# A change to a kernel

A Trainium2 kernel in Tile. Each change is traced through the code before it is run; then its result is given, and at the end why.

## The inputs

The reference program's inputs, by name, type and shape:

~~~text
L0_attn_x: float32 [2, 2048, 256]
L0_attn_ln_gamma: float32 [256]
L0_attn_ln_beta: float32 [256]
L0_attn_W_in: float32 [1024, 256]
L0_attn_conv_w: float32 [512, 1, 4]
L0_attn_conv_b: float32 [512]
L0_attn_W_out: float32 [256, 512]
L0_attn_A: float32 [16, 16]
L0_attn_Bm: float32 [16, 512]
L0_attn_Cm: float32 [16, 512]
L0_ffn_Wq: float32 [256, 512]
L0_ffn_bq: float32 [512]
L0_ffn_bn_gamma: float32 [64]
L0_ffn_bn_beta: float32 [64]
L0_ffn_sub_key0: float32 [32, 32]
L0_ffn_sub_key1: float32 [32, 32]
L0_ffn_expert_down: float32 [256, 256]
L0_ffn_expert_up: float32 [256, 256]
L1_attn_Wq: float32 [256, 256]
L1_attn_bq: float32 [256]
L1_attn_Wk: float32 [256, 256]
L1_attn_bk: float32 [256]
L1_attn_Wv: float32 [256, 256]
L1_attn_bv: float32 [256]
L1_attn_Wo: float32 [256, 256]
L1_attn_bo: float32 [256]
L1_ffn_gate_w: float32 [8, 256]
L1_ffn_gate_b: float32 [8]
L1_ffn_w1: float32 [8, 256, 1024]
L1_ffn_b1: float32 [8, 1024]
L1_ffn_w2: float32 [8, 1024, 256]
L1_ffn_b2: float32 [8, 256]
~~~

## The kernel

This version passes the check below. Parts that the changes do not touch are left out, as marked.

~~~python
from contextlib import ExitStack
import numpy as np
import concourse.bass as bass
import concourse.tile as tile
from concourse import mybir
from concourse._compat import with_exitstack
F32 = mybir.dt.float32
I32 = mybir.dt.int32
AF = mybir.ActivationFunctionType
ALU = mybir.AluOpType
AX = mybir.AxisListType
PSUM = bass.MemoryType.PSUM
DRAM = bass.MemoryType.DRAM
P = 128
B, L, D = 2, 2048, 256
T = B * L
NT = T // P
SW = 512
NST = T // SW
TPS = SW // P
SPB = L // SW
EPS = 1e-5
DI, DS, DC = 512, 16, 4
NI = DI // P
TAU = 4
NBLK = SW // TAU
PERIOD = 68.0
PLAN = dict(
# ... lines 29 to 41 left out
    largest=((67.04, 66.16, 66.17, 66.10), (79.84, 84.11, 84.91, 83.34), (87.86, 88.97, 88.20, 91.73), (116.10, 119.26, 117.05, 115.66)),
# ... lines 43 to 46 left out
    products=((82.01, 79.31), (94.08, 92.53), (114.32, 113.41), (129.20, 128.99)),
    folded=(86.64, 102.13, 120.23, 145.37), pairs_turned=(87.99, 106.94, 122.90, 148.32),
    pairs_end=(104.52, 111.04, 127.74, 150.11), up=(115.81, 155.35), up_end=(119.07, 155.73), scales=159.19,
# ... lines 50 to 55 stand in the diff
NOROW = 1.0 * 2 ** 20
NPC = 2
PH, PQ, PK = 8, 64, 32
PE_N = 256
SENT = -5.0
GONE = -1e30
AH, HD = 16, 16
# ... lines 63 to 68 stand in the diff
PP_GAMMA, PP_BETA, PP_CW, PP_CB, PP_BQ, PP_BNG, PP_BNB, PP_RB, PP_QROW, PP_B1 = 0, 2, 4, 20, 24, 28, 29, 30, 34, 38
PP_N = PP_B1 + E * NF
M_ID, M_TRI, M_ONE, M_MASK, M_AVG, M_SEL = range(6)
@with_exitstack
def layers_kernel(
    ctx: ExitStack,
# ... lines 75 to 103 left out
):
    nc = tc.nc
    V, S, G, PE = nc.vector, nc.scalar, nc.gpsimd, nc.tensor
    keep = ctx.enter_context(tc.tile_pool(name="keep", bufs=1))
# ... lines 108 to 111 left out
    mats = keep.tile([P, 6, P], F32, name="mats")
# ... lines 113 to 116 left out
    for st in range(NST):
# ... lines 118 to 122 left out
    ident = mats[:, M_ID, :]
    def col(c, n=1):
        return pp[:, c:c + n]
    buf = dram.tile([E * CAP, RW], F32, name="buf")
    res = dram.tile([T, D], F32, name="res")
    res_t = res.rearrange("(t p) d -> p t d", p=P)
    def transposed(psum_pool, src, dc, tag="tp"):
        ps = psum_pool.tile([P, SW], F32, tag=tag, name="ps_tp")
        for k in range(TPS):
            PE.transpose(ps[:, k * P:(k + 1) * P], src[:, k, dc * P:(dc + 1) * P], ident)
# ... lines 133 to 167 stand in the diff
                ps2 = c0.enter_context(tc.tile_pool(name="s_p2", bufs=2, space=PSUM))
                an = wk.tile([DS, 10, DS], F32, name="an")
                at = wk.tile([DS, 10, DS], F32, name="at")
                wx_sb = wk.tile([P, NI, D], F32, name="wx_sb")
                bt_sb = wk.tile([P, NI, DS], F32, name="bt_sb")
                nc.scalar.dma_start(an[:, 0, :], a_nat)
                nc.scalar.dma_start(at[:, 0, :], a_tr)
                nc.scalar.dma_start(wx_sb, wx_nat.rearrange("(c p) d -> p c d", p=P))
                nc.scalar.dma_start(bt_sb, bm_tr.rearrange("(c p) s -> p c s", p=P))
                nc.scalar.dma_start(wq_sb, wq0.rearrange("(c p) e -> p c e", p=P))
                nc.scalar.dma_start(w_in_sb, w_in.rearrange("(c p) e -> p c e", p=P))
                G.memset(crep, 0.0)
                for i in range(TAU):
# ... lines 181 to 198 left out
                for i in range(2):
                    xg.append(wk.tile([P, TPS, D + 1], F32, name=f"xg{i}"))
# ... lines 201 to 262 left out
                    ps = ps1.tile([P, SW], F32, tag="mm", name="ps_mm")
# ... lines 264 to 272 left out
                    ps = ps1.tile([P, SW], F32, tag="mm", name="ps_mm")
# ... lines 274 to 292 left out
                kt = wk.tile([P, P], F32, name="kt")
                k2 = wk.tile([P, 1], F32, name="k2")
# ... lines 295 to 302 left out
                ps = ps1.tile([P, SW], F32, tag="mm", name="ps_mm")
# ... lines 304 to 308 left out
                ps = ps1.tile([P, SW], F32, tag="mm", name="ps_mm")
# ... lines 310 to 319 left out
                psm = ps1.tile([P, 2 * NI], F32, tag="st", name="ps_st")
# ... lines 321 to 340 left out
                ps = ps1.tile([P, 2 * NI], F32, tag="st", name="ps_st")
# ... lines 342 to 345 left out
                V.tensor_tensor(dev, dev, dev, ALU.mult)
                V.tensor_tensor(dev, dev, mq[:, NI:], ALU.add)
                V.tensor_reduce(acc1[:, 1:2], dev, AX.X, ALU.add)
                ps = ps1.tile([P, 2 * NI], F32, tag="st", name="ps_st")
                PE.matmul(ps[:, 0:1], mats[:, M_AVG, :], acc1[:, 1:2], start=True, stop=True)
                V.tensor_scalar(acc1[:, 2:3], ps[:, 0:1], EPS, None, ALU.add)
                G.tensor_tensor(acc1[:, 2:3], acc1[:, 2:3], nhalf[:, 0:1], ALU.pow)
                V.tensor_tensor(bn_a, acc1[:, 2:3], col(PP_BNG), ALU.mult)
                V.tensor_scalar(bn_b, col(PP_BQ, NI), mean, bn_a, ALU.subtract, ALU.mult)
                V.tensor_scalar(bn_b, bn_b, col(PP_BNB), None, ALU.add)
            for n in range(E * CAP * RW // (P * ZW)):
                nc.sync.dma_start(buf_z[n], zero)
# ... lines 358 to 363 stand in the diff
                sc2.append(wk.tile([P, NG16, PK + 4], F32, name=f"sc{i}"))
# ... lines 365 to 371 stand in the diff
            def at(t, f, *args):
                start = PLAN[f.__name__]
                for n in args:
                    start = start[n]
                plan.append((t + start, len(plan), f, args))
            def mamba(st, t0):
                b = st // SPB
                rows = xr[:, st * TPS:(st + 1) * TPS, :]
                h = {}
                def once(key, pool, shape, **kw):
                    if key not in h:
                        h[key] = pool.tile(shape, F32, **kw)
                    return h[key]
                def affine(dst, src, k, bias, scale):
# ... lines 386 to 408 stand in the diff
                            PE.matmul(
                                pv[g:g + 32, 0:NBLK], bw[:, dc, :], h["xn2T"][:, dc, i::TAU],
# ... lines 411 to 427 stand in the diff
                    xp = h["xp", m]
# ... lines 429 to 463 stand in the diff
                            ps[:DS, j * d:n], pw[:, 3 * r + j - 1, :], hx[:, 0:n - j * d],
                            start=(j == 1), stop=(j == js[-1]),
                        )
                def scan_added(r):
                    d, n, hx = 4 ** r, NBLK + 1, h["hx"]
                    V.tensor_tensor(hx[:, d:], hx[:, d:], h["sm"][:DS, d:n], ALU.add)
                    if r == 3:
# ... lines 471 to 477 stand in the diff
                    )
                def states_taken():
                    h["s"] = sx[st % 2]
                    for i in range(TAU):
                        g = 32 * (TAU - 1 - i)
                        V.tensor_copy(sx[st % 2][g:g + 32, :, i], h["sm"][g:g + 32, 0:NBLK])
# ... lines 484 to 493 stand in the diff
                def y_end(m):
                    xc = h["xc"][:, m, :]
                    V.tensor_tensor(xc, h["y", m], xc, ALU.add)
                def y_gate(m):
                    xc = h["xc"][:, m, :]
                    G.tensor_tensor(xc, xc, h["sz", m], ALU.mult)
# ... lines 500 to 506 stand in the diff
                            PE.matmul(
                                ps[:, k, :], h["xc"][:, m, c0:c0 + P], w_out_sb[:, m, :],
                                start=(m == 0), stop=(m == NI - 1),
                            )
                def out_end(n):
                    V.tensor_tensor(rows[:, 2 * n:2 * n + 2, :], rows[:, 2 * n:2 * n + 2, :], h["o", n], ALU.add)
                def part(f, *args):
                    at(t0, f, *args)
# ... lines 515 to 551 left out
            xnTs = {}
            def experts(st, t0):
                tok = slice(st * SW, (st + 1) * SW)
                rows = xr[:, st * TPS:(st + 1) * TPS, :]
                h = {}
                def once(key, pool, shape, **kw):
                    if key not in h:
                        h[key] = pool.tile(shape, F32, **kw)
                    return h[key]
                def queries(m):
                    ps = h["qps", m] = ps2.tile([P, SW], F32, tag="q", name="ps_q")
                    for dc in range(2):
                        PE.matmul(
                            ps, wq_sb[:, dc, m * P:(m + 1) * P], xnTs[st][:, dc, :], start=(dc == 0), stop=(dc == 1)
# ... lines 566 to 572 stand in the diff
                def norms():
                    ps = h["psn"] = ps2.tile([P, SW], F32, tag="q", name="ps_q")
# ... lines 575 to 581 stand in the diff
                    for k in range(TPS):
                        PE.transpose(ps[:, k, :], h["nt"][:, k * P:(k + 1) * P], ident)
# ... lines 584 to 590 left out
                def gelus(ec):
                    ps = h["gps", ec] = ps2.tile([P, SW], F32, tag="q", name="ps_q")
# ... lines 593 to 612 left out
                def largest(k, n):
                    m8 = once(("m8", k), wk, [P, NG16, 8], name="m8", bufs=2)
                    for g in range(4 * n, 4 * n + 4):
                        V.max(m8[:, g, :], sc2[k % 2][:, g, 0:PK])
# ... lines 617 to 667 left out
                    ps = h["pt", k] = ps2.tile([P, 2, P], F32, tag="q", name="ps_q")
# ... lines 669 to 677 left out
                    V.tensor_tensor(cT[:, :, (k % 2) * P:(k % 2 + 1) * P], h["pt", k], h["gl"][:, :, here], ALU.mult)
# ... lines 679 to 746 left out
                        tp = h["tp"] = wk.tile([P, TPS], F32, name="tp")
# ... lines 748 to 819 left out
                part(counted)
                part(placed, 0)
# ... lines 822 to 849 stand in the diff
            NU = len(units)
            scores_of = [(qb, kt) for qb in range(SPB) for kt in range(TPS * (qb + 1))]
            SPU = len(scores_of)
            n_all = NU * SPU
            largest_of = [None] * SPU
            for qb, n in enumerate((1, 17, 21, 29)):
                for r in range(TPS - 1):
                    largest_of[n + r] = (TPS * qb + TPS - 2 - r, qb)
            rest = iter(
# ... lines 859 to 906 stand in the diff
                for i, d in enumerate((qT, kT)):
                    d[u] = held[u % 3][i]
# ... lines 909 to 958 stand in the diff
                    V.scalar_tensor_tensor(to, ps[:, 0:P], col(PP_QROW + k), to, ALU.mult, ALU.add)
            def scores(n, j):
                u, (qb, kt) = n // SPU, scores_of[n % SPU]
                c0 = max(0, kt - TPS * qb) * P
                ps = bank([P, SW])
                r = slice(32 * j, 32 * j + 32)
                PE.matmul(
# ... lines 966 to 972 stand in the diff
                        out=p[:, c0:c0 + P], in_=p[:, c0:c0 + P], pattern=[[1, P]],
                        compare_op=ALU.is_ge, fill=0.0, base=0, channel_multiplier=-1,
                    )
            def weighted(n, half):
                u, (qb, kt) = n // SPU, scores_of[n % SPU]
                b, g, z = units[u]
# ... lines 979 to 1006 stand in the diff
                    ps[:, :, :, 0:HD],
                    rd.unsqueeze(3).to_broadcast([P, TPS, 4, HD]),
                    ALU.mult,
                )
            def turned(u, qb):
                b, g, z = units[u]
                ps = bank([P, SW])
                for k in range(TPS):
                    PE.transpose(
# ... lines 1016 to 1022 stand in the diff
                t0 = b * NKT + qb * TPS + 2 * h
# ... lines 1024 to 1030 stand in the diff
                if g == NG - 1 and h == 1:
                    t0 -= 2
                    nc.sync.dma_start(res_t[:, t0:t0 + TPS, :], xr[:, t0:t0 + TPS, :])
                    nc.sync.dma_start(out_t[:, t0:t0 + TPS, :], xr[:, t0:t0 + TPS, :])
# ... lines 1035 to 1064 stand in the diff
                        after(n0 + (10, 21, 33, 42)[qb], turned, u, qb)
                        after(n0 + (11, 23, 36, 43)[qb], added, u, qb, 0)
                        after(n0 + (13, 25, 37, 48)[qb], added, u, qb, 1)
# ... lines 1068 to 1082 stand in the diff
                        f(*args)
                assert not more and not pt and not av
    with ExitStack() as c4:
        wa = c4.enter_context(tc.tile_pool(name="e_a", bufs=2, reuse_waits="tile"))
        wp = c4.enter_context(tc.tile_pool(name="e_w", bufs=2, reuse_waits="tile"))
        wk = c4.enter_context(tc.tile_pool(name="e_k", bufs=2, reuse_waits="tile"))
        ps2 = c4.enter_context(tc.tile_pool(name="e_p", bufs=2, space=PSUM, reuse_waits="tile"))
# ... lines 1090 to 1111 left out
        for e in range(E):
# ... lines 1113 to 1116 left out
                    ps = ps2.tile([P, SW], F32, tag="tp", name="ps_tp")
# ... lines 1118 to 1121 left out
            for f in range(NF):
# ... lines 1123 to 1129 left out
                S.activation(
                    hT[:, f, :].rearrange("p (h n) -> p h n", h=2), ps[:, :, :HC], AF.Relu,
                    bias=col(PP_B1 + e * NF + f),
# ... lines 1133 to 1152 left out
    mats = np.zeros((P, 6, P), f)
# ... lines 1154 to 1165 left out
    tab = np.zeros((SPB, P, 3, SW), f)
# ... lines 1167 to 1174 left out
    mats, small, tab = _constants()
# ... lines 1176 to 1206 left out
        w_rope=np.concatenate(rope_w, axis=1),
        wv=_by_unit(i["L1_attn_Wv"]),
        bv=_by_unit(i["L1_attn_bv"]),
        wo=_by_unit(i["L1_attn_Wo"].T).T,
# ... lines 1211 to 1213 left out
        w1=i["L1_ffn_w1"],
        w2=i["L1_ffn_w2"],
# ... lines 1216 to 1219 left out
        c_tab=tab,
# ... lines 1221 to 1225 left out
    arrays, args = {}, {}
# ... lines 1227 to 1229 left out
        args[name] = nc.dram_tensor(f"in_{name}", a.shape, mybir.dt.from_np(a.dtype), kind="ExternalInput").ap()
# ... lines 1231 to 1235 left out
~~~

## The check

Each version is built for the chip and then run in the instruction-level simulator with its race detector on. The run must end, and the outputs must be finite and agree with the reference within bounds. A version can fail by a data race, a semaphore race, a deadlock, NaN or inf, wrong values, a read of memory that it has not written, or a refusal by the build. The simulator fills memory that was never written with NaN and refuses most reads of bytes that still belong to an earlier tile. Tile gives a tile its slot at its first write; tiles of one tag take their slots in the order in which the code first writes them, while other ready work may be reordered; a deadlock over slots is found when the kernel is built.

## Change 1, to the kernel above

~~~diff
--- before.py
+++ after.py
@@ -50,6 +50,19 @@
     normalised=(161.36, 163.08, 163.81, 162.95), normalised_turned=(164.08, 165.66),
     normalised_taken=(164.36, 168.81), with_bias=193.39, gates=169.82, chosen=174.53, chosen_exp=183.41,
     counted=204.01, placed=(208.91, 210.32), sent=(216.31, 220.22, 225.45, 225.75),
+    attention=80.0,
+    filled=(81.0, 81.1, 81.2, 81.3),
+    tables=(80.1, 80.2),
+    projected=((((90.00, 91.50), (93.00, 94.50)), ((104.00, 105.50), (107.00, 108.50))),),
+    rotated=((((91.00, 92.50), (94.00, 95.50)), ((105.00, 106.50), (108.00, 109.50))),),
+    rotated_out=(((93.50, 96.50), (107.50, 110.50)),),
+    fetched=(97.50, 111.50),
+    values_begun=(((99.00,),),),
+    values_taken=(((100.00,),),),
+    searched=((122.00, 122.90, 123.80, 124.70), (126.00, 126.90, 127.80, 128.70), (130.00, 130.90, 131.80, 132.70), (134.00, 134.90, 135.80, 136.70), (138.00, 138.90, 139.80, 140.70), (142.00, 142.90, 143.80, 144.70), (146.00, 146.90, 147.80, 148.70), (150.00, 150.90, 151.80, 152.70)),
+    searched_taken=((122.45, 123.35, 124.25, 125.15), (126.45, 127.35, 128.25, 129.15), (130.45, 131.35, 132.25, 133.15), (134.45, 135.35, 136.25, 137.15), (138.45, 139.35, 140.25, 141.15), (142.45, 143.35, 144.25, 145.15), (146.45, 147.35, 148.25, 149.15), (150.45, 151.35, 152.25, 153.15)),
+    into_begun=((138.10,),),
+    into_taken=((139.30,),),
 )
 ZW = 2064
 RW = D + 2
@@ -63,6 +76,10 @@
 NG = 2
 MASKED = -1e30
 LEAD = 20
+AHEAD = 8
+BEGUN = 2
+STEP = ("s3", "q0", "s1", "q2", "w0", "s2", "q1", "s0", "q3", "w1", "p0", "p1", "p2", "p3")
+LAST = ("s3", "s1", "s2", "s0", "w0", "w1")
 E, FF, CAP = 8, 1024, 640
 NF = FF // P
 NC = CAP // P
@@ -133,35 +150,36 @@
         return ps
     with tc.tile_pool(name="xt", bufs=1) as xt:
         xnT1 = xt.tile([P, 2, T], F32, name="xnT1")
-        with ExitStack() as c1:
+        with ExitStack() as c3, ExitStack() as c2, ExitStack() as c1:
             wp = c1.enter_context(tc.tile_pool(name="l0_w", bufs=1))
-            w_in_sb = wp.tile([P, 2, 2 * DI], F32, name="w_in_sb")
-            w_out_sb = wp.tile([P, NI, D], F32, name="w_out_sb")
-            wq_sb = wp.tile([P, 2, PH * PQ], F32, name="wq_sb")
-            down_sb = wp.tile([P, 2, PE_N], F32, name="down_sb")
+            mp = c2.enter_context(tc.tile_pool(name="l0_mw", bufs=1, side="right"))
+            w_in_sb = mp.tile([P, 2, 2 * DI], F32, name="w_in_sb")
+            w_out_sb = mp.tile([P, NI, D], F32, name="w_out_sb")
+            wq_sb = mp.tile([P, 2, PH * PQ], F32, name="wq_sb")
+            down_sb = mp.tile([P, 2, PE_N], F32, name="down_sb")
             up_sb = wp.tile([P, 2, D], F32, name="up_sb")
             gate_sb = wp.tile([P, 2, E], F32, name="gate_sb")
             gb = wp.tile([P, E], F32, name="gb")
             bo_b = wp.tile([P, D], F32, name="bo_b")
-            crep = wp.tile([P, DI], F32, name="crep")
-            bw = wp.tile([P, 2, 32], F32, name="bw")
-            lt = wp.tile([P, P], F32, name="lt")
-            tt = wp.tile([DS, TAU, 32], F32, name="tt")
-            pw = wp.tile([DS, 12, DS], F32, name="pw")
-            dg = wp.tile([P, NPC, DC, P], F32, name="dg")
+            crep = mp.tile([P, DI], F32, name="crep")
+            bw = mp.tile([P, 2, 32], F32, name="bw")
+            lt = mp.tile([P, P], F32, name="lt")
+            tt = mp.tile([DS, TAU, 32], F32, name="tt")
+            pw = mp.tile([DS, 12, DS], F32, name="pw")
+            dg = mp.tile([P, NPC, DC, P], F32, name="dg")
             kb = wp.tile([P, P], F32, name="kb")
             bn_a = wp.tile([P, 1], F32, name="bn_a")
             bn_b = wp.tile([P, NI], F32, name="bn_b")
             cnt = [wp.tile([P, TPS, E], F32, name=f"cnt{i}") for i in range(2)]
-            s1 = wp.tile([P, NT], F32, name="s1")
-            b1 = wp.tile([P, NT], F32, name="b1")
-            s1p = wp.tile([P, NT], F32, name="s1p")
-            s2 = wp.tile([P, NT], F32, name="s2")
-            b2n = wp.tile([P, NT], F32, name="b2n")
+            s1 = mp.tile([P, NT], F32, name="s1")
+            b1 = mp.tile([P, NT], F32, name="b1")
+            s1p = mp.tile([P, NT], F32, name="s1p")
+            s2 = mp.tile([P, NT], F32, name="s2")
+            b2n = mp.tile([P, NT], F32, name="b2n")
             halo, carry = [], []
             for b in range(B):
-                halo.append(wp.tile([P, NI, DC - 1], F32, name=f"halo{b}"))
-                carry.append(wp.tile([DS, 1], F32, name=f"carry{b}"))
+                halo.append(mp.tile([P, NI, DC - 1], F32, name=f"halo{b}"))
+                carry.append(mp.tile([DS, 1], F32, name=f"carry{b}"))
             with ExitStack() as c0:
                 wk = c0.enter_context(tc.tile_pool(name="s_k", bufs=1))
                 ps1 = c0.enter_context(tc.tile_pool(name="s_p1", bufs=1, space=PSUM))
@@ -358,6 +376,9 @@
             wk = c1.enter_context(tc.tile_pool(name="l0_k", bufs=1))
             ps1 = c1.enter_context(tc.tile_pool(name="l0_p1", bufs=1, space=PSUM))
             ps2 = c1.enter_context(tc.tile_pool(name="l0_p2", bufs=2, space=PSUM))
+            mk = c2.enter_context(tc.tile_pool(name="l0_mk", bufs=1, side="right"))
+            mp1 = c2.enter_context(tc.tile_pool(name="l0_mp1", bufs=1, space=PSUM, side="right"))
+            mp2 = c2.enter_context(tc.tile_pool(name="l0_mp2", bufs=2, space=PSUM, side="right"))
             NG16 = PH * 2
             sc2 = []
             for i in range(2):
@@ -365,7 +386,7 @@
                 G.memset(sc2[i], SENT)
             sx = []
             for i in range(2):
-                sx.append(wk.tile([P, NBLK, TAU], F32, name=f"sx{i}"))
+                sx.append(mk.tile([P, NBLK, TAU], F32, name=f"sx{i}"))
                 G.memset(sx[i], 0.0)
             ones32 = mats[:, M_SEL, 0:32]
             plan = []
@@ -386,23 +407,23 @@
                     t = st * TPS + k
                     S.activation(dst[:, k, :], src[:, k, :], AF.Identity, bias=bias[:, t:t + 1], scale=scale[:, t:t + 1])
                 def rows_twice(k):
-                    x = once("xn2", wk, [P, TPS, D], tag="xn", name="xn2")
+                    x = once("xn2", mk, [P, TPS, D], tag="xn", name="xn2")
                     affine(x, rows, k, b2n, s2)
                 def rows_twice_turned(dc):
                     h["tp"] = transposed(ps1, h["xn2"], dc)
                 def rows_twice_taken(dc):
                     S.activation(
-                        once("xn2T", wk, [P, 2, SW], name="xn2T")[:, dc, :], h["tp"], AF.Identity, bias=col(PP_BETA + dc), scale=col(PP_GAMMA + dc)
+                        once("xn2T", mk, [P, 2, SW], name="xn2T")[:, dc, :], h["tp"], AF.Identity, bias=col(PP_BETA + dc), scale=col(PP_GAMMA + dc)
                     )
                 def rows_once(k):
-                    affine(once("xn", wk, [P, TPS, D], tag="xn", name="xn"), rows, k, b1, s1)
+                    affine(once("xn", mk, [P, TPS, D], tag="xn", name="xn"), rows, k, b1, s1)
                 def rows_once_turned(dc):
                     h["tp"] = transposed(ps1, h["xn"], dc)
                 def rows_once_taken(dc):
-                    xnTs[st] = once("xnT", wk, [P, 2, SW], name="xnT")
+                    xnTs[st] = once("xnT", mk, [P, 2, SW], name="xnT")
                     S.copy(xnTs[st][:, dc, :], h["tp"])
                 def inputs():
-                    pv = h["pv"] = ps1.tile([P, SW], F32, tag="sm", name="ps_v")
+                    pv = h["pv"] = mp1.tile([P, SW], F32, tag="sm", name="ps_v")
                     for dc in range(2):
                         for i in range(TAU):
                             g = 32 * (TAU - 1 - i)
@@ -411,17 +432,17 @@
                                 start=(dc == 0), stop=(dc == 1),
                             )
                 def inputs_taken():
-                    h["v"] = wk.tile([P, NBLK], F32, name="v_sb")
+                    h["v"] = mk.tile([P, NBLK], F32, name="v_sb")
                     V.tensor_copy(h["v"], h["pv"][:, 0:NBLK])
                 def proj(m):
-                    ps = ps2.tile([P, SW], F32, tag="mm", name="ps_mm")
+                    ps = mp2.tile([P, SW], F32, tag="mm", name="ps_mm")
                     for dc in range(2):
                         PE.matmul(
                             ps, w_in_sb[:, dc, m * P:(m + 1) * P], h["xn2T"][:, dc], start=(dc == 0), stop=(dc == 1)
                         )
                     return ps
                 def x_part(m):
-                    xp = h["xp", m] = wk.tile([P, DC - 1 + SW], F32, name="xp", bufs=2)
+                    xp = h["xp", m] = mk.tile([P, DC - 1 + SW], F32, name="xp", bufs=2)
                     h["xps", m] = proj(m)
                     S.copy(xp[:, 0:DC - 1], halo[b][:, m, :])
                 def x_taken(m):
@@ -429,35 +450,35 @@
                     S.copy(xp[:, DC - 1:], h["xps", m])
                     S.copy(halo[b][:, m, :], xp[:, SW:])
                 def conv_pe(m):
-                    ps = h["cp", m] = ps1.tile([P, SW], F32, tag="y", name="ps_c")
+                    ps = h["cp", m] = mp1.tile([P, SW], F32, tag="y", name="ps_c")
                     xp = h["xp", m]
                     for k in range(DC):
                         PE.matmul(ps, dg[:, m, k, :], xp[:, k:k + SW], start=(k == 0), stop=(k == DC - 1))
                 def conv_pe_gate(m):
-                    xc = once("xc", wk, [P, NI, SW], name="xc")
+                    xc = once("xc", mk, [P, NI, SW], name="xc")
                     S.activation(xc[:, m, :], h["cp", m], AF.Silu, bias=col(PP_CB + m))
                 def conv_dve(m, k):
                     w = PP_CW + DC * m
                     xp = h["xp", m]
                     if k == 0:
-                        acc = h["acc", m] = ps1.tile([P, SW], F32, tag="y", name="ps_c")
+                        acc = h["acc", m] = mp1.tile([P, SW], F32, tag="y", name="ps_c")
                         V.tensor_scalar(acc, xp[:, DC - 1:], col(w + DC - 1), col(PP_CB + m), ALU.mult, ALU.add)
                     else:
                         acc = h["acc", m]
                         V.scalar_tensor_tensor(acc, xp[:, k - 1:k - 1 + SW], col(w + k - 1), acc, ALU.mult, ALU.add)
                 def conv_dve_gate(m):
-                    xc = once("xc", wk, [P, NI, SW], name="xc")
+                    xc = once("xc", mk, [P, NI, SW], name="xc")
                     S.activation(xc[:, m, :], h["acc", m], AF.Silu)
                 def ends():
-                    h["sm"] = ps1.tile([P, SW], F32, tag="sm", name="ps_e")
+                    h["sm"] = mp1.tile([P, SW], F32, tag="sm", name="ps_e")
                     PE.matmul(h["sm"][:DS, 0:NBLK], lt[:, 0:DS], h["v"], start=True, stop=True)
                 def ends_taken():
-                    hx = h["hx"] = wk.tile([DS, NBLK + 1], F32, name="hx")
+                    hx = h["hx"] = mk.tile([DS, NBLK + 1], F32, name="hx")
                     V.tensor_copy(hx[:, 0:1], carry[b])
                     V.tensor_copy(hx[:, 1:], h["sm"][:DS, 0:NBLK])
                 def scan_round(r):
                     d, n, hx = 4 ** r, NBLK + 1, h["hx"]
-                    ps = h["sm"] = ps1.tile([P, SW], F32, tag="sm", name="ps_h")
+                    ps = h["sm"] = mp1.tile([P, SW], F32, tag="sm", name="ps_h")
                     js = [j for j in (1, 2, 3) if j * d < n]
                     for j in js:
                         PE.matmul(
@@ -471,7 +492,7 @@
                         V.tensor_copy(carry[b], hx[:, NBLK:])
                 def states():
                     hx = h["hx"]
-                    ps = h["sm"] = ps1.tile([P, SW], F32, tag="sm", name="ps_s")
+                    ps = h["sm"] = mp1.tile([P, SW], F32, tag="sm", name="ps_s")
                     PE.matmul(ps[:, 0:NBLK], lt, h["v"], start=True, stop=False)
                     PE.matmul(
                         ps[:, 0:NBLK], tt.rearrange("p a b -> p (a b)"), hx[:, 0:NBLK], start=False, stop=True
@@ -484,10 +505,10 @@
                 def z_part(m):
                     h["zps", m] = proj(NI + m)
                 def z_gate(m):
-                    h["sz", m] = wk.tile([P, SW], F32, name="sz", bufs=2)
+                    h["sz", m] = mk.tile([P, SW], F32, name="sz", bufs=2)
                     S.activation(h["sz", m], h["zps", m], AF.Sigmoid)
                 def y_part(m):
-                    ps = h["y", m] = ps1.tile([P, SW], F32, tag="y", name="ps_y")
+                    ps = h["y", m] = mp1.tile([P, SW], F32, tag="y", name="ps_y")
                     PE.matmul(
                         ps, crep[:, m * P:(m + 1) * P], h["s"].rearrange("p k i -> p (k i)"), start=True, stop=True
                     )
@@ -500,7 +521,7 @@
                 def rows_sum(k):
                     affine(rows, rows, k, b1, s1p)
                 def out(n):
-                    ps = h["o", n] = ps2.tile([P, 2, D], F32, tag="mm", name="ps_o")
+                    ps = h["o", n] = mp2.tile([P, 2, D], F32, tag="mm", name="ps_o")
                     for k in range(2):
                         c0 = (2 * n + k) * P
                         for m in range(NI):
@@ -566,7 +587,7 @@
                         )
                 def queries_taken(m):
                     ps = h["qps", m]
-                    h["sq", m] = wk.tile([P, SW], F32, name="sq", bufs=4)
+                    h["sq", m] = mk.tile([P, SW], F32, name="sq", bufs=4)
                     S.activation(h["sq", m], ps, AF.Square, bias=bn_b[:, m:m + 1], scale=bn_a)
                     qn = once("qn", wk, [P, NI, SW], name="qn", bufs=2)
                     S.activation(qn[:, m, :], ps, AF.Identity, bias=bn_b[:, m:m + 1], scale=bn_a)
@@ -575,7 +596,7 @@
                     for m in range(NI):
                         PE.matmul(ps[32 * m:32 * m + 32, :], ones32, h.pop(("sq", m)), start=True, stop=True)
                 def norms_root():
-                    h["nt"] = wk.tile([P, SW], F32, name="nt")
+                    h["nt"] = mk.tile([P, SW], F32, name="nt")
                     S.activation(h["nt"], h["psn"], AF.Sqrt)
                 def norms_turned():
                     ps = h["psn"] = ps1.tile([P, TPS, P], F32, tag="ms", name="ps_ms")
@@ -822,28 +843,6 @@
                 part(placed, 1)
                 for k in range(TPS):
                     part(sent, k)
-            for st in range(NST):
-                mamba(st, st * PERIOD)
-                experts(st, st * PERIOD)
-            ET = mybir.EngineType
-            with tc.manual_schedule(engines={ET.PE, ET.DVE, ET.Activation, ET.Pool}):
-                for t, n, f, args in sorted(plan, key=lambda p: p[:2]):
-                    f(*args)
-        with ExitStack() as c3:
-            wp = c3.enter_context(tc.tile_pool(name="a_w", bufs=1))
-            wk = c3.enter_context(tc.tile_pool(name="a_k", bufs=1))
-            ps_m = c3.enter_context(tc.tile_pool(name="a_m", bufs=7, space=PSUM))
-            ps1 = c3.enter_context(tc.tile_pool(name="a_1", bufs=1, space=PSUM))
-            wr_sb = wp.tile([P, 2, 4, P], F32, name="wr_sb")
-            wv_sb = wp.tile([P, 2, D], F32, name="wv_sb")
-            wo_sb = wp.tile([P, NG, D], F32, name="wo_sb")
-            bv_b = wp.tile([P, D], F32, name="bv_b")
-            nc.sync.dma_start(
-                wr_sb.rearrange("p c k m -> p c (k m)"), w_rope.rearrange("(c p) m -> p c m", p=P)
-            )
-            nc.sync.dma_start(wv_sb, wv.rearrange("(c p) m -> p c m", p=P))
-            nc.sync.dma_start(bv_b, bv.partition_broadcast(P))
-            nc.sync.dma_start(wo_sb, wo.rearrange("(g p) m -> p g m", p=P))
             NKT = L // P
             VW = 8 * (HD + 1) + 15
             units = [(b, g, z) for b in range(B) for g in range(NG) for z in range(2)]
@@ -859,48 +858,93 @@
                 [(TPS * qb + r, kc) for qb in range(SPB) for r in range(TPS) for kc in range(qb + (r == TPS - 1))]
             )
             largest_of = [c or next(rest) for c in largest_of]
+            first_of = [(TPS * qb + r, kc) for qb in range(SPB) for r in range(TPS) for kc in range(qb + 1)]
             qT, kT, mx, left, av, pt = {}, {}, {}, {}, {}, {}
-            av_sb, ctx_sb, cT, rope = {}, {}, {}, {}
+            av_sb, ctx_sb, cT, rope, a = {}, {}, {}, {}, {}
             def bank(shape):
-                return ps_m.tile(shape, F32, tag="p1", name="ps_p1")
+                n = a["banks"]
+                a["banks"] += 1
+                pool = "m" if "m2" not in a or n % 7 < 3 else "m2"
+                return a[pool].tile(shape, F32, tag="p1", name="ps_p1")
             qk_d = dram.tile([B, 2, 2, P, L], F32, name="qk_d")
-            held = [[wp.tile([P, L], F32, name=f"{rows}{n}") for rows in ("qT", "kT")] for n in range(3)]
+            held, vas = {}, {}
+            def attention():
+                c2.close()
+                w = a["w"] = c3.enter_context(tc.tile_pool(name="a_w", bufs=1, side="right", reuse_waits="tile"))
+                a["k"] = c3.enter_context(tc.tile_pool(name="a_k", bufs=1, side="right", reuse_waits="tile"))
+                a["m"] = c3.enter_context(tc.tile_pool(name="a_m", bufs=3, space=PSUM, side="right", reuse_waits="tile"))
+                a["1"] = c3.enter_context(tc.tile_pool(name="a_1", bufs=1, space=PSUM, side="right", reuse_waits="tile"))
+                a["banks"] = 0
+                a["wr"] = w.tile([P, 2, 4, P], F32, name="wr_sb")
+                a["wv"] = w.tile([P, 2, D], F32, name="wv_sb")
+                a["bv"] = w.tile([P, D], F32, name="bv_b")
+                a["mask"] = w.tile([P, SW], F32, name="mask_w")
+                a["pads"] = [w.tile([P, P], F32, name=f"mpad{i}") for i in range(2)]
+                held[0] = [w.tile([P, L], F32, name=f"{rows}0") for rows in ("qT", "kT")]
+                vas[0] = w.tile([P, NKT, VW], F32, name="va0")
+                nc.sync.dma_start(
+                    a["wr"].rearrange("p c k m -> p c (k m)"), w_rope.rearrange("(c p) m -> p c m", p=P)
+                )
+                nc.sync.dma_start(a["wv"], wv.rearrange("(c p) m -> p c m", p=P))
+                nc.sync.dma_start(a["bv"], bv.partition_broadcast(P))
+            def filled(n):
+                if n < 2:
+                    G.memset(held[0][n], float(n))
+                elif n == 2:
+                    for m in a["pads"]:
+                        G.memset(m, 0.0)
+                    G.memset(a["mask"], 0.0)
+                    G.tensor_copy(a["mask"][:, SW - P:], mats[:, M_MASK, :])
+                else:
+                    G.memset(vas[0], 1.0)
+            def attention_rest():
+                w = a["w2"] = c3.enter_context(tc.tile_pool(name="a_w2", bufs=1, reuse_waits="tile"))
+                a["k2"] = c3.enter_context(tc.tile_pool(name="a_k2", bufs=1, reuse_waits="tile"))
+                a["m2"] = c3.enter_context(tc.tile_pool(name="a_m2", bufs=4, space=PSUM, reuse_waits="tile"))
+                a["banks"] = 0
+                a["wo"] = w.tile([P, NG, D], F32, name="wo_sb")
+                nc.sync.dma_start(a["wo"], wo.rearrange("(g p) m -> p g m", p=P))
+                for n in (1, 2):
+                    held[n] = [w.tile([P, L], F32, name=f"{rows}{n}") for rows in ("qT", "kT")]
+                vas[1] = w.tile([P, NKT, VW], F32, name="va1")
             def prepared(n):
                 G.memset(held[n][0], 0.0)
                 G.memset(held[n][1], 1.0)
             def cleared(u):
                 G.memset(held[u % 3][0], 0.0)
-            prepared(0)
-            mpads = [wp.tile([P, P], F32, name=f"mpad{i}") for i in range(2)]
-            for m in mpads:
-                G.memset(m, 0.0)
-            mask_w = wp.tile([P, SW], F32, name="mask_w")
-            G.memset(mask_w, 0.0)
-            G.tensor_copy(mask_w[:, SW - P:], mats[:, M_MASK, :])
-            vas = [wp.tile([P, NKT, VW], F32, name=f"va{i}") for i in range(2)]
-            G.memset(vas[0], 1.0)
-            va = {(b, g): vas[(b * NG + g) % 2] for b in range(B) for g in range(NG)}
+            def ones_filled():
+                G.memset(vas[1], 1.0)
+            def va_of(b, g):
+                return vas[(b * NG + g) % 2]
+            def tables(c):
+                a["tab", c] = a["k"].tile([P, 3, SW], F32, name="tab")
+                nc.sync.dma_start(a["tab", c], c_tab[c])
+            def projected(b, c, i, o):
+                tok = slice(b * L + c * SW, b * L + (c + 1) * SW)
+                ps = a["ps", b, c, i, o] = bank([P, SW])
+                for dc in range(2):
+                    PE.matmul(ps, a["wr"][:, dc, 2 * i + o, :], xnT1[:, dc, tok], start=(dc == 0), stop=(dc == 1))
+            def rotated(b, c, i, o):
+                tab = a["tab", c]
+                bias = col(PP_RB + 2 * i + o)
+                both = a.pop(("ps", b, c, i, o)).unsqueeze(1).to_broadcast([P, 2, SW])
+                if o == 0:
+                    rope[i] = a["k"].tile([P, 2, SW], F32, name="rot", bufs=2)
+                    V.scalar_tensor_tensor(rope[i], both, bias, tab[:, 0:2, :], ALU.add, ALU.mult)
+                else:
+                    a["t2"] = a["k"].tile([P, 2, SW], F32, name="t2")
+                    V.scalar_tensor_tensor(a["t2"], both, bias, tab[:, 1:3, :], ALU.add, ALU.mult)
+            def rotated_out(b, c, i):
+                here = slice(c * SW, (c + 1) * SW)
+                G.tensor_tensor(rope[i], rope[i], a["t2"], ALU.subtract)
+                nc.sync.dma_start(qk_d[b, i].rearrange("z p l -> p z l")[:, :, here], rope[i])
             def project(b, c, i, o):
-                here = slice(c * SW, (c + 1) * SW)
-                tok = slice(b * L + c * SW, b * L + (c + 1) * SW)
                 if (i, o) == (0, 0):
-                    rope["tab"] = wk.tile([P, 3, SW], F32, name="tab")
-                    nc.sync.dma_start(rope["tab"], c_tab[c])
-                tab = rope["tab"]
-                ps = bank([P, SW])
-                for dc in range(2):
-                    PE.matmul(ps, wr_sb[:, dc, 2 * i + o, :], xnT1[:, dc, tok], start=(dc == 0), stop=(dc == 1))
-                bias = col(PP_RB + 2 * i + o)
-                both = ps.unsqueeze(1).to_broadcast([P, 2, SW])
-                if o == 0:
-                    rope["rot"] = wk.tile([P, 2, SW], F32, name="rot", bufs=2)
-                    V.scalar_tensor_tensor(rope["rot"], both, bias, tab[:, 0:2, :], ALU.add, ALU.mult)
-                else:
-                    rot = rope["rot"]
-                    t2 = wk.tile([P, 2, SW], F32, name="t2")
-                    V.scalar_tensor_tensor(t2, both, bias, tab[:, 1:3, :], ALU.add, ALU.mult)
-                    G.tensor_tensor(rot, rot, t2, ALU.subtract)
-                    nc.sync.dma_start(qk_d[b, i].rearrange("z p l -> p z l")[:, :, here], rot)
+                    tables(c)
+                projected(b, c, i, o)
+                rotated(b, c, i, o)
+                if o:
+                    rotated_out(b, c, i)
             def fetch(u, c0, c1):
                 b, g, z = units[u]
                 here = slice(c0 * SW, c1 * SW)
@@ -909,50 +953,70 @@
                     for j in range(4):
                         r = (4 * g + j) * HD
                         nc.sync.dma_start(d[u][32 * j:32 * j + HD, here], qk_d[b, i, z, r:r + HD, here])
+            def fetched(c):
+                fetch(0, c, c + 1)
             def values(b, g, c):
-                ps = bank([P, TPS, P])
+                values_begun(b, g, c)
+                values_taken(b, g, c)
+            def values_begun(b, g, c):
+                ps = a["vps", b, g, c] = bank([P, TPS, P])
                 for k in range(TPS):
                     c0 = b * L + c * SW + k * P
                     for dc in range(2):
                         PE.matmul(
-                            ps[:, k, :], xnT1[:, dc, c0:c0 + P], wv_sb[:, dc, g * P:(g + 1) * P],
+                            ps[:, k, :], xnT1[:, dc, c0:c0 + P], a["wv"][:, dc, g * P:(g + 1) * P],
                             start=(dc == 0), stop=(dc == 1),
                         )
-                va_h = va[b, g][:, :, 0:8 * (HD + 1)].rearrange("p k (h c) -> p k h c", c=HD + 1)
+            def values_taken(b, g, c):
+                ps = a.pop(("vps", b, g, c))
+                va_h = va_of(b, g)[:, :, 0:8 * (HD + 1)].rearrange("p k (h c) -> p k h c", c=HD + 1)
                 V.tensor_tensor(
                     va_h[:, c * TPS:(c + 1) * TPS, :, 0:HD],
                     ps.rearrange("p k (h d) -> p k h d", d=HD),
-                    bv_b[:, g * P:(g + 1) * P].rearrange("p (h d) -> p h d", d=HD)
+                    a["bv"][:, g * P:(g + 1) * P].rearrange("p (h d) -> p h d", d=HD)
                     .unsqueeze(1).to_broadcast([P, TPS, 8, HD]),
                     ALU.add,
                 )
             def largest(n, j):
-                u, (qt, kc) = n // SPU, largest_of[n % SPU]
+                searched(n, j)
+                searched_taken(n, j)
+            def searched(n, j):
+                u, (qt, kc) = n // SPU, (largest_of if n >= SPU else first_of)[n % SPU]
                 nk = qt // TPS + 1
                 if (u, qt) not in mx:
-                    mx[u, qt] = wk.tile([P, 4, SPB], F32, name="mx", bufs=12)
+                    mx[u, qt] = a["k"].tile([P, 4, SPB], F32, name="mx", bufs=12)
                     left[u, qt] = 4 * nk
                 w = SW if kc < nk - 1 else (qt % TPS + 1) * P
                 r = slice(32 * j, 32 * j + 32)
-                ps = bank([P, SW])
+                ps = a["sps", n, j] = bank([P, SW])
                 PE.matmul(
                     ps[:, :w], qT[u][r, qt * P:(qt + 1) * P], kT[u][r, kc * SW:kc * SW + w], start=True, stop=True
                 )
+            def searched_taken(n, j):
+                u, (qt, kc) = n // SPU, (largest_of if n >= SPU else first_of)[n % SPU]
+                nk = qt // TPS + 1
+                w = SW if kc < nk - 1 else (qt % TPS + 1) * P
+                ps = a.pop(("sps", n, j))
                 to = mx[u, qt][:, j, kc:kc + 1]
                 if kc == nk - 1:
                     V.tensor_tensor_reduce(
-                        out=ps[:, :w], in0=ps[:, :w], in1=mask_w[:, SW - w:], scale=1.0, scalar=2 * MASKED,
+                        out=ps[:, :w], in0=ps[:, :w], in1=a["mask"][:, SW - w:], scale=1.0, scalar=2 * MASKED,
                         op0=ALU.add, op1=ALU.max, accum_out=to,
                     )
                 else:
                     V.tensor_reduce(to, ps[:, :w], AX.X, ALU.max)
                 left[u, qt] -= 1
                 if not left[u, qt]:
-                    m = mpads[(u * SPB + qt // TPS) % 2].rearrange("p (j r) -> p j r", r=32)
+                    m = a["pads"][(u * SPB + qt // TPS) % 2].rearrange("p (j r) -> p j r", r=32)
                     V.tensor_reduce(m[:, :, HD + qt % TPS], mx.pop((u, qt))[:, :, :nk], AX.X, ALU.max, negate=True)
             def into_queries(u, qb):
-                ps = bank([P, SW])
-                PE.transpose(ps[:, 0:P], mpads[(u * SPB + qb) % 2], ident)
+                into_begun(u, qb)
+                into_taken(u, qb)
+            def into_begun(u, qb):
+                ps = a["mps", u, qb] = bank([P, SW])
+                PE.transpose(ps[:, 0:P], a["pads"][(u * SPB + qb) % 2], ident)
+            def into_taken(u, qb):
+                ps = a.pop(("mps", u, qb))
                 for k in range(TPS):
                     c0 = qb * SW + k * P
                     to = qT[u][:, c0:c0 + P]
@@ -966,7 +1030,7 @@
                     ps[:, c0:], kT[u][r, kt * P:(kt + 1) * P], qT[u][r, qb * SW + c0:(qb + 1) * SW],
                     start=True, stop=True,
                 )
-                p = pt[n, j] = wk.tile([P, SW], F32, name="pt", bufs=8)
+                p = pt[n, j] = a["k"].tile([P, SW], F32, name="pt", bufs=8)
                 S.activation(p[:, c0:], ps[:, c0:], AF.Exp, scale=HD ** -0.5)
                 if kt >= TPS * qb:
                     G.affine_select(
@@ -979,28 +1043,28 @@
                 lo = max(half * SW // 2, (kt - TPS * qb) * P)
                 hi = (half + 1) * SW // 2
                 if kt == half == 0:
-                    av[u, qb] = ps1.tile([P, SW], F32, tag="av", name="ps_av")
+                    av[u, qb] = a["1"].tile([P, SW], F32, tag="av", name="ps_av")
                 for j in range(4):
                     v0 = (4 * z + j) * (HD + 1)
                     if lo < hi:
                         PE.matmul(
-                            av[u, qb][32 * j:32 * j + 32, lo:hi], va[b, g][:, kt, v0:v0 + 32], pt[n, j][:, lo:hi],
+                            av[u, qb][32 * j:32 * j + 32, lo:hi], va_of(b, g)[:, kt, v0:v0 + 32], pt[n, j][:, lo:hi],
                             start=(kt == half == 0), stop=(kt == TPS * qb + 2 * half + 1), skip_group_check=True,
                         )
                     if half:
                         del pt[n, j]
             def taken(u, qb):
-                av_sb[u, qb] = wk.tile([P, SW], F32, name="av_sb", bufs=2)
-                S.copy(av_sb[u, qb], av.pop((u, qb)))
+                av_sb[u, qb] = a["k2"].tile([P, SW], F32, name="av_sb", bufs=2)
+                (S.copy if u < NU - 1 or qb == 0 else V.tensor_copy)(av_sb[u, qb], av.pop((u, qb)))
             def divided(u, qb):
                 b, g, z = units[u]
                 if z == 0 and qb == 0:
-                    ctx_sb[b, g] = wk.tile([P, NKT, 2, 4 * HD], F32, name="ctx_sb")
-                a = av_sb.pop((u, qb))
+                    ctx_sb[b, g] = a["k2"].tile([P, NKT, 2, 4 * HD], F32, name="ctx_sb")
+                src = av_sb.pop((u, qb))
                 ps = bank([P, TPS, 4, 32])
                 for k in range(TPS):
-                    PE.transpose(ps[:, k].rearrange("p j r -> p (j r)"), a[:, k * P:(k + 1) * P], ident)
-                rd = wk.tile([P, TPS, 4], F32, name="rd", bufs=2)
+                    PE.transpose(ps[:, k].rearrange("p j r -> p (j r)"), src[:, k * P:(k + 1) * P], ident)
+                rd = a["k2"].tile([P, TPS, 4], F32, name="rd", bufs=2)
                 V.reciprocal(rd, ps[:, :, :, HD])
                 V.tensor_tensor(
                     ctx_sb[b, g][:, qb * TPS:(qb + 1) * TPS, z, :].rearrange("p k (j d) -> p k j d", d=HD),
@@ -1016,7 +1080,7 @@
                         ps[:, k * P:(k + 1) * P],
                         ctx_sb[b, g][:, qb * TPS + k].rearrange("p z d -> p (z d)"), ident,
                     )
-                cT[u, qb] = wk.tile([P, SW], F32, name="cT")
+                cT[u, qb] = a["k2"].tile([P, SW], F32, name="cT")
                 S.copy(cT[u, qb], ps)
             def added(u, qb, h):
                 b, g, z = units[u]
@@ -1024,7 +1088,7 @@
                 ps = bank([P, 2, D])
                 for k in range(2):
                     PE.matmul(
-                        ps[:, k, :], cT[u, qb][:, (2 * h + k) * P:(2 * h + k + 1) * P], wo_sb[:, g, :],
+                        ps[:, k, :], cT[u, qb][:, (2 * h + k) * P:(2 * h + k + 1) * P], a["wo"][:, g, :],
                         start=True, stop=True,
                     )
                 V.tensor_tensor(xr[:, t0:t0 + 2, :], xr[:, t0:t0 + 2, :], ps, ALU.add)
@@ -1035,30 +1099,19 @@
             more = {}
             def after(step, f, *args):
                 more.setdefault(step, []).append((f, args))
-            first = -LEAD - 1
-            for c, step in enumerate((first, first + 1, first + 5, first + 15)):
-                for i in range(2):
-                    for o in range(2):
-                        after(step, project, 0, c, i, o)
-                after(step, fetch, 0, c, c + 1)
-                after(step + 2, values, 0, 0, c)
             for n in (1, 2):
-                after(first + 6 + 2 * n, prepared, n)
-            after(first + 12, G.memset, vas[1], 1.0)
-            n = iter((3, 7, 12, 16, 22, 26, 28, 31, 38, 42, 46, 54, 58, 63, 72, 93))
-            for c in range(SPB):
-                for i in range(2):
-                    for o in range(2):
-                        after(next(n), project, 1, c, i, o)
+                after(2 * n, prepared, n)
+            after(6, lambda: G.memset(vas[1], 1.0))
             for u in range(NU):
                 n0 = u * SPU
                 if u >= 3:
                     after(n0 - 2 * SPU + 9, cleared, u)
                 if u:
-                    after(max(n0 - SPU - LEAD + 16, 0) if u < 3 else n0 - 2 * SPU + 16, fetch, u, 0, SPB)
+                    after(max(n0 - SPU - LEAD + 16, 10) if u < 3 else n0 - 2 * SPU + 16, fetch, u, 0, SPB)
                 for qb in range(SPB):
                     end = n0 + TPS * (qb + 1) * (qb + 2) // 2
-                    after(n0 + (-16, 2, 4, 22)[qb], into_queries, u, qb)
+                    if u:
+                        after(n0 + (-16, 2, 4, 22)[qb], into_queries, u, qb)
                     after(end, taken, u, qb)
                     after(n0 + (8, 15, 29, 41)[qb], divided, u, qb)
                     if units[u][2] == 1:
@@ -1068,15 +1121,51 @@
             for k in range(1, B * NG):
                 for c in range(SPB):
                     after((k - 1) * 2 * SPU + (21, 22, 42, 62)[c], values, k // NG, k % NG, c)
+            def searches(n):
+                return min(n_all, n + LEAD, AHEAD + (3 * n + 1) // 2)
+            for qb in range(1, SPB):
+                need = TPS * (qb + 1) * (qb + 2) // 2
+                after(next(n for n in range(n_all) if searches(n + 1) >= need), into_queries, 0, qb)
+            for st in range(NST):
+                mamba(st, st * PERIOD)
+                experts(st, st * PERIOD)
+            def begin(f, *args):
+                at((NST - 1) * PERIOD, f, *args)
+            begin(attention)
+            for n in range(4):
+                begin(filled, n)
+            for c in range(BEGUN):
+                begin(tables, c)
+                for i in range(2):
+                    for o in range(2):
+                        begin(projected, 0, c, i, o)
+                        begin(rotated, 0, c, i, o)
+                    begin(rotated_out, 0, c, i)
+                begin(fetched, c)
+            begin(values_begun, 0, 0, 0)
+            begin(values_taken, 0, 0, 0)
+            for n in range(AHEAD):
+                for j in range(4):
+                    begin(searched, n, j)
+                    begin(searched_taken, n, j)
+            begin(into_begun, 0, 0)
+            begin(into_taken, 0, 0)
             ET = mybir.EngineType
             with tc.manual_schedule(engines={ET.PE, ET.DVE, ET.Activation, ET.Pool}):
-                for n in range(first, n_all + 10):
-                    for what in ("s3", "q0", "s1", "q2", "w0", "s2", "q1", "s0", "q3", "w1"):
+                for t, n, f, args in sorted(plan, key=lambda p: p[:2]):
+                    f(*args)
+                c1.close()
+                attention_rest()
+                for n in range(n_all + 10):
+                    more_searches = searches(n + 1) - searches(n) if n < n_all else 0
+                    for what in STEP if n < n_all - LEAD else LAST:
                         j = int(what[1])
-                        if what[0] == "s" and 0 <= n < n_all:
+                        if what[0] == "s" and n < n_all:
                             scores(n, j)
-                        if what[0] == "q" and 0 <= n + LEAD < n_all:
-                            largest(n + LEAD, j)
+                        if what[0] == "q" and more_searches > 0:
+                            largest(searches(n), j)
+                        if what[0] == "p" and more_searches > 1:
+                            largest(searches(n) + 1, j)
                         if what[0] == "w" and 0 < n <= n_all:
                             weighted(n - 1, j)
                     for f, args in sorted(more.pop(n, ()), key=lambda m: m[0] is not taken):
~~~

### Trace

1. The hunks, in order.
 - PLAN gains start times for the attention functions; AHEAD=8, BEGUN=2, STEP and LAST are new.
 - The layer-0 weights split between `wp` (left) and `mp` (right side, stack c2).
 - `l0_mk`, `l0_mp1` and `l0_mp2` open on the right; sx, xn2, xnT, xp, xc, sq, nt and tags "sm", "y", "mm" move there.
 - The plan execution and the separate c3 block are removed.
 - `bank` chooses between `a["m"]` and `a["m2"]`; `held` and `vas` become dicts, filled in `attention()` and `attention_rest()`.
 - `project`, `values`, `largest` and `into_queries` split into begun and taken halves.
 - `taken` and `divided` use `a["k2"]`; `added` uses `a["wo"]`.
 - The registrations in `more` change: the batch 0 and batch 1 project loops, the fetches of unit 0 and the values of (0,0) go out.
 - The new `begin` calls and the merged manual schedule come in.

2. PSUM banks. Does the split exceed eight? Left: "tp" 1, "ms" 1, "q" 2 = 4. Right: "sm" 1, "y" 1, "mm" 2 = 4. The total is 8. After `c2.close()` the right side holds a_m 3 + a_1 1 = 4; after `c1.close()` the left holds a_m2 4. Still 8. In `bank`, n%7<3 gives 3 tiles to "m" and 4 to "m2" per round, matching the bufs. This closes.

3. Pool nesting. On the right, mp, mk, mp1 and mp2 belong to c2 and leave together before the c3 pools enter. On the left, wp, wk, ps1 and ps2 belong to c1 and leave before a_w2 enters. The setup pool s_k sits on the left above wp and ends before l0_k. The order is last in, first out on each side.

4. Does anything use `mk` or `mp` after `attention` at 80.0 of the last period? `sq`, `nt`, `xnT`, `wq_sb` and `down_sb` are among the candidates. Largest starts at 66.10, so queries and norms come before it. The plan times of `gelus` and its body are left out, so this stays undecided and carries no verdict.

5. Search counts. `searches(0)`=8 matches the `searched` calls of `begin`, which cover n = 0 to 7. `first_of` entries 0 to 7 are (0,0),(1,0),(2,0),(3,0),(4,0),(4,1),(5,0),(5,1), which need chunks 0 and 1 only. For qb=1, need is 12: searches(2)=11 and searches(3)=13, so `into_queries` lands at step 2, before scores of qb 1 at step 4. For qb=2, need 24: searches(11)=25, step 10, before 12. For qb=3, need 40: searches(21)=40, step 20, before 24. The min with n+LEAD takes over at m=21 or later without skipping: at m=24, 44 against 44. At most two searches per step are made, one by "q" and one by "p". These counts close.

6. Who writes the rotated queries and keys? The writer is
 `nc.sync.dma_start(qk_d[b, i].rearrange("z p l -> p z l")[:, :, here], rope[i])`
 in `rotated_out`, with `here` = c*SW to (c+1)*SW. Its callers are the `begin` loop and `project`. The `begin` loop is `for c in range(BEGUN)` with b = 0, so c = 0 and c = 1: columns 0 to 1023 of qk_d[0], both i and both z.

7. Does anything call `project` for the rest? The removed lines are `after(step, project, 0, c, i, o)` for c = 0..3 and `after(next(n), project, 1, c, i, o)`, with their loops. The added lines in that hunk are `after(2 * n, prepared, n)`, `after(6, lambda: G.memset(vas[1], 1.0))`, the changed fetch step and the `if u` around `into_queries`. The last hunk adds `into_queries` for unit 0, the `begin` calls and the step loop, among others, and no call of `project`. `project` is defined and never called. The lines left out are unchanged and precede its definition or lie outside the block, so they supply no call. Columns 1024 to 2047 of qk_d[0] and all of qk_d[1] have no writer.

8. Unit 0 itself. `begin(fetched, c)` fills held[0] for c = 0 and 1. For c = 2 and 3, qT[0] keeps the memset 0.0 and kT[0] the memset 1.0 from `filled`. These are finite but wrong. Searches for chunk 2 begin at first_of entry 12. Likewise `values_begun(0, 0, 0)` is the only value chunk of (0,0); the `after` loop for values starts at k=1, so chunks 1 to 3 of vas[0] stay at 1.0. From step 4 to step 11 the scores of qb 1 reach kt up to 7, and weighted reads such rows: finite and wrong.

9. Unit 1. The step is max(40 - 40 - 20 + 16, 10) = 10, with `fetch, u, 0, SPB`, so `here` is 0 to 2048. The loop copies
 `nc.sync.dma_start(d[u][32 * j:32 * j + HD, here], qk_d[b, i, z, r:r + HD, here])`
 for b=0, z=1. The source spans columns 1024 to 2047, never written. `prepared(1)` at step 2 cleared the SBUF destination, but this DMA replaces it with the unwritten DRAM bytes, which the simulator holds as NaN. Unit 2 (units[2] = (0,1,0)) does the same with z=0. Units 4 to 7 read qk_d[1], of which no byte is written.

10. Does an order or guard cover the read? A semaphore orders only existing accesses; no write exists to order. `qk_d` is one tile, partly written, so its first write exists and the fetch can issue. The copy is reached on every schedule, as step 10 is unconditional.

11. Other new accesses, briefly. `a["mask"]` and `a["pads"]` are written in `filled(2)` at 81.2 before the searches at 122. `a["bv"]` and `a["wv"]` are loaded in `attention`. mx is 12 tiles in `a["k"]`; first_of finishes a query tile before the next, so few are live. In `divided`, the renamed `src` avoids hiding the dict `a`. `V.tensor_copy` out of PSUM into SBUF is legal for VectorE. The matmuls with lhsT slices of 32 rows start at 32j on both operands. None fails.

12. Weighing. Wrong finite data in unit 0 is certain but would show only at the output comparison. The read of unwritten qk_d bytes by the fetch of unit 1 is equally certain and comes earlier in the run. The forecast is a failure on a read of memory never written, with NaN in an output as the neighbouring label. The unseen plan times of step 4 leave a small chance of an earlier refusal.

Verdict before the run: it reads memory that it has not written, or goes out of bounds (chance of passing: 3 in 100).

### Result

The version produced NaN or inf.

~~~text
NonfiniteError: qk_d_632 has 16384 nan elements, 50%
~~~

## Trying a fix

Steps 7 and 9 found it: each DMA of the `fetch` for unit 1 reads HD × 2048 elements, and the half past column 1023 is 16 × 1024 = 16384, the message's 50%. The calls for `project`, unit 0's chunks 2 and 3 and its remaining `values` (step 8) must return.

~~~diff
--- before.py
+++ after.py
@@ -1103,4 +1103,16 @@
                 after(2 * n, prepared, n)
             after(6, lambda: G.memset(vas[1], 1.0))
+            for c, step in ((2, 0), (3, 2)):
+                for i in range(2):
+                    for o in range(2):
+                        after(step, project, 0, c, i, o)
+                after(step, fetch, 0, c, c + 1)
+            for c, step in ((1, 1), (2, 3), (3, 5)):
+                after(step, values, 0, 0, c)
+            n = iter((3, 7, 12, 16, 22, 26, 28, 31, 38, 42, 46, 54, 58, 63, 72, 93))
+            for c in range(SPB):
+                for i in range(2):
+                    for o in range(2):
+                        after(next(n), project, 1, c, i, o)
             for u in range(NU):
                 n0 = u * SPU
~~~

Chunk 2 arrives after step 0, before search 12 in step 2; chunk 3 after step 2, before search 24 and unit 1's fetch in step 10. Batch 1 ends at step 93, before the fetch at 96. Values precede `weighted` at steps 9, 21 and 37. The new risk is the single `tab` slot; batch 0 finishes with it before batch 1 starts at step 3. A later fault hidden by the NaN remains possible. Chance of passing: 84 in 100.

The patched version passed the check.

The run confirms that the restored calls suffice in the simulator; the patched version was not run on a chip. It cures the fault: every column that is fetched now has a writer, and `begin` keeps its early work on chunks 0 and 1. Chunk 3 could come as late as step 9 for search 24, if the list for batch 1, which shares the `tab` slot, also started later and still ended before the fetch at step 96; no run tried this. No run tested the `values` calls alone.

## Why change 1 failed

The deciding rule has two parts. By the check, the simulator fills memory that was never written with NaN. A wait can order a read only behind a write that exists. Before the change, the removed loops called `project` for every chunk of both batches, ahead of the fetches that read them, and `values` for every chunk of unit 0. A chip would be harmed too: by the code, the attention would use leftover DRAM bytes as queries and keys.

The trace in hindsight. Steps 6, 7 and 9 decided it: the writers of `qk_d`, the missing calls, and the fetch at step 10. The trace expected a refused read, with NaN as the neighbouring outcome; the message reports NaN elements in `qk_d`. Step 8's second fault, missing chunks of `held[0]` and `vas[0]`, is real in the code and is mended in the patched version. Step 4 rested on left-out lines; the pass of the patched version, with the same pool closings, settles that doubt for the simulator only.

To carry over. When a change splits a producer into early calls and removes the old loops, list which batches and chunks the new calls write, and compare that set with the full range that each later fetch reads.
